# A change to a kernel

A Trainium2 kernel in raw Bass. Each change is traced through the code before it is run; then its result is given, and at the end why.

## The inputs

The reference program's inputs, by name, type and shape:

~~~text
x: float32 [32, 256, 128]
adj: float32 [32, 256, 256]
L0_gnn_w_se: float32 [3, 128]
L0_gnn_b_se: float32 [3]
L0_gnn_conv1_w: float32 [128, 128, 1]
L0_gnn_bn1_g: float32 [128]
L0_gnn_bn1_b: float32 [128]
L0_gnn_bn1_m: float32 [128]
L0_gnn_bn1_v: float32 [128]
L0_gnn_conv2_w: float32 [128, 128, 17]
L0_gnn_bn2_g: float32 [128]
L0_gnn_bn2_b: float32 [128]
L0_gnn_bn2_m: float32 [128]
L0_gnn_bn2_v: float32 [128]
L0_gnn_w_msg: float32 [128, 128]
L0_gnn_b_msg: float32 [128]
L0_gnn_w_ih: float32 [384, 256]
L0_gnn_b_ih: float32 [384]
L0_gnn_w_hh: float32 [384, 128]
L0_gnn_b_hh: float32 [384]
~~~

## The kernel

This version passes the check below. Parts that the changes do not touch are left out, as marked.

~~~python
from contextlib import ExitStack
import numpy as np
import concourse.bass as bass
from concourse import mybir
ALU = mybir.AluOpType
ACT = mybir.ActivationFunctionType
F32 = mybir.dt.float32
F32R = mybir.dt.float32r
P = 128
B = 32
N = 256
TAPS = 17
PAD = 8
EPS = 1e-5
GB = 8
NG = B // GB
C = GB * N
PH = 4
NI = N // PH
J = (N + 2 * PAD) // PH
JP = PAD // PH
CH = 512
NC = C // CH
MB = N // P
NB = CH // P
TG = TAPS // 4
SL = GB * J
QS = SL // NC
RUN = QS - 4 * JP
KIND = 16
Q = GB // 4
MW = P + 4
# ... lines 33 to 52 left out
def build(nc, xt_d, xn_d, adj_d, first_d, wsm_d, wcv_d, idn_d, bmsg_d, out_d):
    with ExitStack() as ctx:
        def sb(name, shape, dt=F32):
            return ctx.enter_context(nc.sbuf_tensor(name, shape, dt))
        def sem(name):
            return ctx.enter_context(nc.semaphore(name))
        x = sb("x", [P, C])
        xr = sb("xr", [P, 4, CH])
        xs, r = xr[:, 0:2, :], xr[:, 2:4, :]
        x_hi, x_lo = sb("x_hi", [P, C], F32R), sb("x_lo", [P, C], F32R)
        xn = sb("xn", [P, C // P, P])
        adj = sb("adj", [P, 2, 2, MB, N])
        H = sb("H", [P, PH, SL])
        EF = sb("EF", [P, 2, 10, QS])
        V_hi, V_lo = sb("V_hi", [P, NS, SL], F32R), sb("V_lo", [P, NS, SL], F32R)
        cw_hi = sb("cw_hi", [P, TAPS + NSUM * TG, P], F32R)
        cw_lo = sb("cw_lo", [P, TAPS + NSUM * TG, P], F32R)
        w_hl = sb("w_hl", [P, 2, NW, P], F32R)
# ... lines 71 to 77 stand in the diff
        sq3, sq, sqn = sb("sq3", [P, MB * 4, 3]), sb("sq", [P, MB * 4, 1]), sb("sqn", [P, MB * 4, 1])
        U = sb("U", [P, 2, MB, 4, 32], F32R)
        LR = sb("LR", [P, 2, N], F32R)
        msg = sb("msg", [P, GB, MB, P])
        m_hi, m_lo = sb("m_hi", [P, C], F32R), sb("m_lo", [P, C], F32R)
        c_hi, c_lo = sb("c_hi", [P, C], F32R), sb("c_lo", [P, C], F32R)
        ones_r, bmsg_r = m_hi[:, 0:P], m_hi[:, P:P + MW]
        z, hn = sb("z", [P, 2, CH]), sb("hn", [P, 2, CH])
        A = [z[:, 0], r[:, 0], z[:, 1], r[:, 1]]
        stats = first[:, 0:96].rearrange("p (n s) -> p n s", s=6)
        mv = first[:, 96:P].rearrange("p (n s) -> p n s", s=2)
        rstd = sb("rstd", [P, C // P])
        shift = sb("shift", [P, NC, NB])
        pconst = sb("pconst", [P, 5])
        ef = EF[:, :, :, :].rearrange("p u a b -> p (u a b)")
        P1_first = hn
        P1_later = ef[:, 2 * CH:4 * CH].rearrange("p (c n) -> p c n", c=2)
        S_later = [hn[:, 0, :]] + [ef[:, (j % 2) * CH:(j % 2 + 1) * CH] for j in (1, 2)]
        S_first = [x[:, CH:2 * CH], xr[:, 0], xr[:, 1]]
        E_all = ef[:, 0:4 * SL].rearrange("p (c j) -> p c j", c=4)
        F_one = ef[:, 4 * SL:5 * SL]
        w_rest = ef[:, 0:(NW - NF) * P]
        taps = xn
        tapsum = [x[:, i * CH:(i + 1) * CH].rearrange("p (g o) -> p g o", g=TG) for i in range(4)]
        tapsum.append(hn[:, 0, :].rearrange("p (g o) -> p g o", g=TG))
        last_tap = z[:, 1, 0:P].rearrange("p (g o) -> p g o", g=1)
        bmsg = z[0:2, 1, P:P + MW]
        w_hhr = z[:, 1, CH - P:CH]
        bank = [ctx.enter_context(nc.psum_tensor(f"bank{i}", [P, CH], F32)) for i in range(8)]
        conv1_bank = bank[0]
        msg_bank = [bank[1], bank[7]]
        lr_bank = [bank[6], bank[1]]
        turn_bank = [bank[6], bank[6], bank[6], bank[0]]
        turn_final_bank = [bank[0], bank[1]]
        r_bank, z_bank, in_bank, hn_bank = bank[2], bank[3], bank[4], bank[5]
        dist_bank = bank[2:6]
        nmp_bank = [bank[1], bank[0]]
        conv2_bank = [bank[6], bank[7]]
        conv1_first_bank = [bank[0], bank[2], bank[3], bank[4]]
        lr_first_bank = [bank[5], bank[0]]
        msg_first_bank = [bank[1], bank[0], bank[2], bank[3], bank[4], bank[5]]
        x_loaded = [sem(f"x_loaded{k}") for k in range(NC)]
        xs_loaded = [sem(f"xs_loaded{s}") for s in range(2)]
        xn_loaded = [sem(f"xn_loaded{k}") for k in range(NC)]
        adj_loaded = [sem(f"adj_loaded{s}") for s in range(2)]
        out_stored = [sem(f"out_stored{k}") for k in range(NC)]
        bias_loaded, taps_loaded = sem("bias_loaded"), sem("taps_loaded")
        first_loaded, gatesw_loaded = sem("first_loaded"), sem("gatesw_loaded")
        warm_ready = sem("warm_ready")
        pconst_ready, eps_added, pool_step = sem("pconst_ready"), sem("eps_added"), sem("pool_step")
        vec_ready, setup_step = sem("vec_ready"), sem("setup_step")
        whi_ready, small_ready, gatesw_ready = sem("whi_ready"), sem("small_ready"), sem("gatesw_ready")
        tapsum_ready, cwhi_ready, cw_ready = sem("tapsum_ready"), sem("cwhi_ready"), sem("cw_ready")
        xhi_ready, x_ready = sem("xhi_ready"), sem("x_ready")
        conv1_done, h_ready = sem("conv1_done"), sem("h_ready")
        rows_step, rows_ready = sem("rows_step"), sem("rows_ready")
        lr_done, lr_ready = sem("lr_done"), sem("lr_ready")
        msg_done, msg_ready = sem("msg_done"), sem("msg_ready")
        dist_done, exp_ready, a_ready = sem("dist_done"), sem("exp_ready"), sem("a_ready")
        nmp_done, mhi_ready, m_ready = sem("nmp_done"), sem("mhi_ready"), sem("m_ready")
        d_ready, vahi_ready, va_ready = sem("d_ready"), sem("vahi_ready"), sem("va_ready")
        h3hi_ready, h3_ready = sem("h3hi_ready"), sem("h3_ready")
# ... lines 140 to 145 stand in the diff
        conv2_done, s_ready, prod_used = sem("conv2_done"), sem("s_ready"), sem("prod_used")
        t_step, t_ready, chi_ready, c_ready = sem("t_step"), sem("t_ready"), sem("chi_ready"), sem("c_ready")
        gx_done, rhn_done, in_done, z_done = sem("gx_done"), sem("rhn_done"), sem("in_done"), sem("z_done")
        r_ready, hn_ready, z_ready, n_ready = sem("r_ready"), sem("hn_ready"), sem("z_ready"), sem("n_ready")
        gated_ready, narg_ready, diff_ready, f_ready = (
            sem("gated_ready"), sem("narg_ready"), sem("diff_ready"), sem("f_ready"))
        shift_ready, act_out_ready = sem("shift_ready"), sem("act_out_ready")
        turn_done, y_ready = sem("turn_done"), sem("y_ready")
        stats_ready, mv_ready, rstd_ready, out_ready = (
            sem("stats_ready"), sem("mv_ready"), sem("rstd_ready"), sem("out_ready"))
        block = ctx.enter_context(nc.Block())
        def chunk(t, k):
            return t[:, k * CH:(k + 1) * CH]
        def nodes(t, b, mb):
            return t[:, b * N + mb * P:b * N + (mb + 1) * P]
        def both_blocks(bank):
            return bank[:, 0:MB * MW].rearrange("p (m c) -> p m c", m=MB)
# ... lines 163 to 175 left out
        def _(sp):
            def load_x(g, k):
                sp.dma_start(chunk(x, k), xt_d[g, :, k * CH:(k + 1) * CH]).then_inc(x_loaded[k], 16)
            def load_xs(g, k):
                sp.dma_start(xs[:, k % 2], xt_d[g, :, k * CH:(k + 1) * CH]).then_inc(xs_loaded[k % 2], 16)
            def load_xn(g, k):
                sp.dma_start(xn[:, NB * k:NB * k + NB, :],
                             xn_d[g, :, NB * k:NB * k + NB, :]).then_inc(xn_loaded[k], 16)
            def load_adj(g, pair):
                sp.dma_start(adj[:, pair % 2], adj_d[g, pair]).then_inc(adj_loaded[pair % 2], 16)
            def store(g, k):
                sp.wait_ge(out_ready, 4 * g + k + 1)
                sp.dma_start(out_d[g, :, NB * k:NB * k + NB, :],
                             xn[:, NB * k:NB * k + NB, :]).then_inc(out_stored[k], 16)
            def store_last(g):
                def rows(a, b):
                    return out_d[g, :, a:b, :], xn[:, a:b, :]
                sp.wait_ge(out_ready, 4 * g + 1)
                sp.dma_start(*rows(0, NB)).then_inc(out_stored[0], 16)
                for k in (1, 2):
                    sp.wait_ge(act_out_ready, k)
# ... lines 197 to 205 stand in the diff
            sp.dma_start(first[:, :], first_d[:, :]).then_inc(first_loaded, 16)
            sp.dma_start(bmsg, bmsg_d[:, :]).then_inc(bias_loaded, 16)
            sp.dma_start(taps[:, :, :], wcv_d[:, 0:TAPS - 1, :]).then_inc(taps_loaded, 16)
            sp.dma_start(last_tap, wcv_d[:, TAPS - 1:TAPS, :]).then_inc(taps_loaded, 16)
            sp.dma_start(idn[:, :], idn_d[:, :]).then_inc(idn_loaded, 16)
            sp.dma_start(w_hhr, wsm_d[:, 0:P]).then_inc(hhr_loaded, 16)
            load_adj(0, 0)
            load_adj(0, 1)
            sp.wait_ge(cw_ready, 4)
            load_x(0, 0)
            load_x(0, 2)
            sp.wait_ge(prod_used, 2)
            load_x(0, 1)
            load_adj_late(0, 2)
            sp.wait_ge(cw_ready, 7)
            load_x(0, 3)
            sp.wait_ge(slot_diff, 4)
            sp.dma_start(w_rest, wsm_d[:, P:]).then_inc(gatesw_loaded, 16)
            load_adj_late(0, 3)
            sp.wait_ge(cw_ready, NP)
            for k in range(NC):
                load_xn(0, k)
            for s in range(2):
                sp.wait_ge(prod_used, 4 + 2 * s)
                load_xs(1, s)
            def group(g, more):
                for s in range(2):
                    sp.wait_ge(a_ready, 8 * g + 2 * s + 6)
                    load_adj(g + 1, s)
                for k in range(NC):
                    sp.wait_ge(diff_ready, 4 * g + k + 1)
                    load_x(g + 1, k)
                    if k < 2:
                        sp.wait_ge(msg_done, 8 * g + 2 * k + 10)
                        load_xs(g + 1, k + 2)
                if more:
                    for s in range(2):
                        sp.wait_ge(msg_done, 8 * g + 2 * s + 14)
# ... lines 244 to 248 left out
                for k in range(NC):
                    sp.wait_ge(out_stored[k], 16 * g + 16)
                    load_xn(g + 1, k)
            with sp.Fori(0, NG - 2) as g:
# ... lines 253 to 255 left out
            for k in range(NC):
                sp.wait_ge(out_stored[k], 16 * NG + (16 if k == NC - 1 else 0))
        @block.tensor
        def _(pe):
            def mm(out, lhs, rhs, start=False, stop=False):
                return nc.tensor.matmul(out, lhs, rhs, start=start, stop=stop, skip_group_check=True)
            def three(out, w_h, w_l, v_h, v_l, start, stop):
                mm(out, w_h, v_h, start=start)
                mm(out, w_h, v_l)
                return mm(out, w_l, v_h, stop=stop)
            def conv1_first(k):
                pe.wait_ge(xs_loaded[min(k, 1)], 16)
                mm(conv1_first_bank[k][:, :], w_first, xr[:, k], start=True, stop=True).then_inc(conv1_done, 1)
# ... lines 269 to 274 left out
            def spread(bank, cols, start):
                rows = bmsg_r[:, :].rearrange("p (o d) -> p o d", o=1).broadcast_to([P, cols // MW, MW])
                return mm(bank[:, 0:cols].rearrange("p (m c) -> p m c", c=MW), ones_r[:, :], rows, start=start)
            def messages(g, b, first=False):
# ... lines 279 to 284 left out
                bank, k = msg_first_bank[b % 6] if first else msg_bank[b % 2], b // 2
                out = both_blocks(bank)
                src = xr[:, k] if first else xs[:, k % 2]
                if first:
                    spread(bank, MB * MW, True)
                for mb in range(MB):
                    own = src.rearrange("p (n b) -> p b n", b=2)[:, b % 2, mb * P:(mb + 1) * P]
                    last = mm(out[:, mb], own, wm[:, :], stop=(mb == MB - 1))
# ... lines 293 to 296 left out
            def turn_rows(g, q, first=False):
# ... lines 298 to 301 left out
                for i in range(2):
                    for mb in range(MB):
                        last = nc.tensor.transpose(out[:, i * N + mb * P:i * N + (mb + 1) * P],
                                                   f32(U[:, i, mb]).rearrange("p b k -> p (b k)"), idn[:, :])
                last.then_inc(lr_done, 1)
            def distances(g, q, first=False):
# ... lines 308 to 313 left out
                for mb in range(MB):
                    for i in range(4):
                        rows = slice(32 * i, 32 * i + KIND)
                        last = mm(dist_bank[i][:, mb * N:(mb + 1) * N], LR[rows, 0, mb * P:(mb + 1) * P],
                                  LR[rows, 1, :], start=True, stop=True)
                        if mb == MB - 1:
                            last.then_inc(dist_done, 1)
            def gather(g, b, first):
# ... lines 322 to 325 left out
                elif b == 2:
                    if first:
                        pe.wait_ge(lr_ready, 2)
                    else:
                        pe.wait_ge(y_ready, 4 * g)
                elif b % 2 == 0:
                    pe.wait_ge(m_ready, 4 * g + pair - 1)
                for mb in range(MB):
                    last = mm(nmp_bank[pair % 2][:, :].rearrange("p (n b) -> p b n", b=2)[:, b % 2], msg[:, b, mb, :],
                              A[b % 4][:, mb * N:(mb + 1) * N], start=(b % 2 == 0 and mb == 0), stop=(mb == MB - 1))
                last.then_inc(nmp_done, 1)
            def conv2(g, n, first):
# ... lines 338 to 348 left out
                if n == 0 and not first:
                    pe.wait_ge(y_ready, 4 * g - 1)
# ... lines 351 to 364 left out
            def first_between(n):
# ... lines 366 to 369 left out
                elif n == 1:
                    pe.wait_ge(idn_loaded, 16)
# ... lines 372 to 407 left out
            def gates(g, k, last):
# ... lines 409 to 421 left out
                if k == NC - 1 and not last:
                    pe.wait_ge(y_ready, 4 * g + 2)
# ... lines 424 to 446 left out
            def turn(g, k, last):
# ... lines 448 to 450 left out
                elif k in (1, 2):
                    pe.wait_ge(y_ready, 4 * g + k)
                elif k == NC - 1 and not last:
                    pe.wait_ge(h_ready, 4 * g + 8)
                for j in range(NB):
                    turned = nc.tensor.transpose(turn_bank[k][:, j * P:(j + 1) * P],
                                                 r[:, k % 2, j * P:(j + 1) * P], idn[:, :])
                turned.then_inc(turn_done, 1)
            def gates_final(g):
                k = NC - 1
                xk, mk, ck = ((chunk(a, k), chunk(b, k)) for a, b in ((x_hi, x_lo), (m_hi, m_lo), (c_hi, c_lo)))
                def part(out, w, v, start=False, stop=False):
                    return three(out[:, :], w_hi[:, w, :], w_lo[:, w, :], v[0], v[1], start, stop)
                pe.wait_ge(r_ready, 4 * g + k)
                part(r_bank, HHR, xk, start=True)
                part(r_bank, IMR, mk)
                pe.wait_ge(hn_ready, 4 * g + k)
                part(hn_bank, HHN, xk, start=True, stop=True)
                part(r_bank, ICR, ck, stop=True).then_inc(rhn_done, 1)
                turn(g, k - 1, True)
                pe.wait_ge(narg_ready, 4 * g + k)
                part(in_bank, IMN, mk, start=True)
                part(in_bank, ICN, ck, stop=True).then_inc(in_done, 1)
                pe.wait_ge(z_ready, 4 * g + k)
                part(z_bank, HHZ, xk, start=True)
                part(z_bank, IMZ, mk)
# ... lines 477 to 487 stand in the diff
                    if last and k == NC - 1:
                        gates_final(g)
                        turn_final(g)
                    else:
                        gates(g, k, last)
                        if k >= 1:
                            turn(g, k - 1, last)
                    if not last:
                        messages(g + 1, 2 * k)
                        messages(g + 1, 2 * k + 1)
            def warm(n, blocks):
                rows = ones_r[:, :].rearrange("p (o d) -> p o d", o=1).broadcast_to([P, blocks, P])
                for _ in range(n):
                    mm(bank[7][:, 0:blocks * P], ones_r[:, :], rows, start=True, stop=True)
            pe.wait_ge(warm_ready, 2)
            warm(WARM[0], 4)
            pe.wait_ge(first_loaded, 16)
# ... lines 505 to 518 left out
        def _(act):
            def v(c):
                return vec[:, c:c + 1]
            def split_x(g, k, first):
                if first:
                    act.wait_ge(x_loaded[k], 16)
                    src = chunk(x, k)
                else:
                    act.wait_ge(xs_loaded[k % 2], 32 * g + 16 * (k // 2))
                    src = xs[:, k % 2]
                    act.wait_ge(gx_done, 4 * g + k - 3)
                nc.scalar.activation(chunk(x_hi, k), src, ACT.Copy).then_inc(xhi_ready, 1)
            def relu1(g, k, first=False):
                act.wait_ge(conv1_done, 4 * g + k + 1)
                src = (conv1_first_bank[k] if first else conv1_bank)[:, :].rearrange("p (c m) -> p c m", c=PH)
                dst = H[:, :, k * QS + 2 * JP:k * QS + 2 * JP + RUN]
                nc.scalar.activation(dst, src, ACT.Relu, bias=v(SH1), scale=v(SC1)).then_inc(h_ready, 1)
# ... lines 536 to 540 left out
            def set_bias(g, b):
# ... lines 542 to 545 left out
                rows = bias_rows[:, :].rearrange("p (o d) -> p o d", o=1).broadcast_to([P, MB, MW])
                nc.scalar.activation(both_blocks(msg_bank[b % 2]), rows, ACT.Copy).then_inc(bias_set, 1)
# ... lines 548 to 550 left out
            def operands(g, q, first=False):
# ... lines 552 to 554 left out
                src = (lr_first_bank if first else lr_bank)[q]
                nc.scalar.activation(LR[:, :, :], src[:, :].rearrange("p (i n) -> p i n", i=2),
# ... lines 557 to 572 left out
            def slot_high(slot, src, done, n):
                act.wait_ge(done, n)
                nc.scalar.activation(V_hi[:, slot, :], src, ACT.Copy).then_inc(slot_hi, 1)
# ... lines 576 to 579 left out
            def shared(g, j, first):
# ... lines 581 to 585 left out
                src, dst = conv2_bank[(3 * j) % 2][:, :], (S_first if first else S_later)[j]
                nc.scalar.activation(dst, src, ACT.Identity,
                                     bias=(v(SH2) if j == 0 else 0.0), scale=v(SC2)).then_inc(s_ready, 1)
# ... lines 589 to 633 left out
                weights(g, 6)
                shared(g, 2, first)
                relu2(g, 1)
                weights(g, 7)
                if first:
                    gates_hi()
                sums_hi(g, 2)
                if first:
                    split_x(0, 1, True)
                relu2(g, 2)
                if first:
                    split_x(0, 2, True)
                sums_hi(g, 3)
                relu2(g, 3)
                if first:
                    split_x(0, 3, True)
            def normalise(g, k, js=range(NB)):
# ... lines 651 to 657 stand in the diff
                for k in range(NC):
                    final = last and k == NC - 1
                    if not last:
                        split_x(g + 1, k, False)
                        if k == 0:
                            set_bias(g + 1, 0)
                        set_bias(g + 1, 2 * k + 1)
                        if k == NC - 1:
                            operands(g + 1, 0)
                    act.wait_ge(rhn_done, 4 * g + k + 1)
                    nc.scalar.activation(r[:, k % 2, :], r_bank[:, :], ACT.Tanh, bias=v(BR), scale=0.5).then_inc(r_ready, 1)
                    nc.scalar.activation(hn[:, k % 2, :], hn_bank[:, :], ACT.Identity, bias=v(BH),
                                         scale=0.5).then_inc(hn_ready, 1)
                    if not last and k in (1, 2):
                        late_hi(g + 1, k - 1)
                    if not last:
                        relu1(g + 1, k)
                        h3_hi(g + 1, k)
                    if not final:
                        act.wait_ge(z_done, 4 * g + k + 1)
                        nc.scalar.activation(z[:, k % 2, :], z_bank[:, :], ACT.Tanh, bias=v(BZ),
                                             scale=0.5).then_inc(z_ready, 1)
                    act.wait_ge(narg_ready, 4 * g + k + 1)
                    nc.scalar.activation(hn[:, k % 2, :], hn[:, k % 2, :], ACT.Tanh,
                                         bias=cst[:, BIN:BIN + 1]).then_inc(n_ready, 1)
                    if not last:
                        message(g + 1, 2 * k)
                        d_hi(g + 1, k)
                        if k < NC - 1:
                            set_bias(g + 1, 2 * k + 2)
                        message(g + 1, 2 * k + 1)
                    if final:
                        act.wait_ge(z_done, 4 * g + k + 1)
                        for h in range(2):
                            half = slice(h * N, (h + 1) * N)
                            nc.scalar.activation(z[:, k % 2, half], z_bank[:, half], ACT.Tanh, bias=v(BZ),
# ... lines 694 to 700 stand in the diff
            act.wait_ge(first_loaded, 16)
            nc.scalar.activation(w_hi[:, 0, :], w_first, ACT.Copy).then_inc(whi_ready, 1)
            sums = cw_hi[:, TAPS:, :].rearrange("p (s g) o -> p s g o", g=TG)
            def sum_hi(s):
                nc.scalar.activation(sums[:, s], tapsum[s], ACT.Copy).then_inc(cwhi_ready, 1)
            def tap_hi(f):
                dst, src = (t[:, 0:TAPS - 1, :].rearrange("p (g k) o -> p g k o", k=4)[:, :, f] for t in (cw_hi, taps))
                nc.scalar.activation(dst, src, ACT.Copy).then_inc(cwhi_ready, 1)
            def gates_hi():
                act.wait_ge(gatesw_loaded, 16)
                nc.scalar.activation(w_hi[:, NF:, :], w_rest.rearrange("p (a b) -> p a b", b=P),
                                     ACT.Copy).then_inc(whi_ready, 1)
            act.wait_ge(warm_ready, 3)
            act.wait_ge(bn1_ready, 1)
            relu1(0, 0, True)
            h3_hi(0, 0)
            for k in (1, 2, 3):
# ... lines 718 to 747 left out
        def _(pool):
            def rsqrt(dst, src, eps, n):
                shape = [P, dst.shape[1]]
                nc.gpsimd.tensor_tensor(dst, src, eps.broadcast_to(shape), ALU.add).then_inc(eps_added, 1)
                pool.wait_ge(eps_added, n)
                return nc.gpsimd.tensor_tensor(dst, dst, pconst[:, 2:3].broadcast_to(shape), ALU.pow)
# ... lines 754 to 757 left out
                nc.gpsimd.tensor_tensor(dst, a, b, op).then_inc(pool_step, 1)
                steps[0] += 1
                pool.wait_ge(pool_step, steps[0])
            for c, value in enumerate((EPS, 4.0 * EPS, -0.5, 0.5, -1.0)):
                nc.gpsimd.memset(pconst[:, c:c + 1], value).then_inc(pconst_ready, 1)
            pool.wait_ge(pconst_ready, 5)
            pool.wait_ge(first_loaded, 16)
            rsqrt(pair(vec, ISD1), pair(cst, V1), pconst[:, 0:1], 1).then_inc(eps_added, 1)
            pool.wait_ge(eps_added, 2)
            step(pair(vec, SC1), pair(vec, ISD1), pair(cst, G1), ALU.mult)
            step(pair(vec, TM1), pair(vec, SC1), pair(cst, M1), ALU.mult)
            nc.gpsimd.tensor_tensor(pair(vec, SH1), pair(cst, B1), pair(vec, TM1), ALU.subtract).then_inc(bn1_ready, 1)
            pool.wait_ge(bn1_ready, 1)
            half_c = pconst[:, 3:4]
            step(pair(vec, TM1), pair(cst, BIR), pair(cst, BHR), ALU.add)
            step(pair(vec, BR), pair(vec, TM1), half_c.broadcast_to([P, 2]), ALU.mult)
            nc.gpsimd.tensor_tensor(vec[:, BH:BH + 1], cst[:, BHN:BHN + 1], half_c, ALU.mult).then_inc(vec_ready, 1)
            def chunk_rstd(g, k):
# ... lines 776 to 786 stand in the diff
            def step(ins):
                steps[0] += 1
                ins.then_inc(setup_step, 1)
                dve.wait_ge(setup_step, steps[0])
            def v(c):
                return vec[:, c:c + 1]
            def con(c, n=P):
                return cst[0:n, c:c + 1]
            TT, TS, STT = nc.vector.tensor_tensor, nc.vector.tensor_scalar, nc.vector.scalar_tensor_tensor
            def setup_small():
                rows = H[:, :, :].rearrange("p c (k m) -> p (c k) m", k=NC)
                nc.vector.memset(f32(ones_r[:, :]), 0.0).then_inc(warm_ready, 1)
                dve.wait_ge(warm_ready, 1)
                nc.vector.memset(f32(ones_r[0:2, :]), 1.0).then_inc(warm_ready, 1)
                nc.vector.memset(rows[:, :, 0:2 * JP], 0.0)
                nc.vector.memset(rows[:, :, 2 * JP + RUN:QS], 0.0).then_inc(warm_ready, 1)
                nc.vector.memset(f32(U[:, :, :, :, :]), 0.0)
# ... lines 804 to 807 left out
                TT(w_lo[:, 0, :], w_first, f32(w_hi[:, 0, :]), ALU.subtract).then_inc(small_ready, 1)
            def setup_messages():
# ... lines 810 to 812 left out
                STT(bmsg_r[0:2, :], f32(bmsg_r[0:2, :]), con(KNM, 2), bmsg, ALU.mult,
                    ALU.add).then_inc(small_ready, 1)
            def setup_bias():
                dve.wait_ge(vec_ready, 1)
                step(TS(v(NSC2), v(SC2), -1.0, None, ALU.mult))
            def setup_sum(i, a, b):
                t = taps[:, :, :].rearrange("p (g k) o -> p g k o", k=4)
                return TT(tapsum[i], t[:, :, a, :], t[:, :, b, :], ALU.add)
            def setup_hhr_lo():
                dve.wait_ge(whi_ready, 2)
                TT(w_lo[:, 1, :], w_hhr, f32(w_hi[:, 1, :]), ALU.subtract).then_inc(hhr_ready, 1)
            def setup_gates_lo():
                dve.wait_ge(whi_ready, 3)
                TT(w_lo[:, NF:, :], w_rest.rearrange("p (a b) -> p a b", b=P), f32(w_hi[:, NF:, :]),
                   ALU.subtract).then_inc(gatesw_ready, 1)
            lo_sums, hi_sums = (c[:, TAPS:, :].rearrange("p (s g) o -> p s g o", g=TG) for c in (cw_lo, cw_hi))
            def setup_sum_lo(s, n):
                dve.wait_ge(cwhi_ready, n)
                return TT(lo_sums[:, s], tapsum[s], f32(hi_sums[:, s]), ALU.subtract)
            def setup_last_tap_lo(n):
                dve.wait_ge(cwhi_ready, n)
                return TT(cw_lo[:, TAPS - 1:TAPS, :], last_tap, f32(cw_hi[:, TAPS - 1:TAPS, :]),
                          ALU.subtract)
            def setup_tap_lo(f, n):
                dve.wait_ge(cwhi_ready, n)
                dst, src, hi = (t[:, 0:TAPS - 1, :].rearrange("p (g k) o -> p g k o", k=4)[:, :, f]
                                for t in (cw_lo, taps, cw_hi))
                return TT(dst, src, f32(hi), ALU.subtract)
            def split_x(g, k, first):
                dve.wait_ge(xhi_ready, 4 * g + k + 1)
                src = chunk(x, k) if first else xs[:, k % 2]
                TT(chunk(x_lo, k), src, f32(chunk(x_hi, k)), ALU.subtract).then_inc(x_ready, 1)
            def shifted(a, n, q):
                flat = H[:, :, :].rearrange("p a b -> p (a b)")
                at = a * SL + q * QS + 2
                return flat[:, at:at + n * SL].rearrange("p (a b) -> p a b", a=n)[:, :, 0:QS]
            def early_differences(g, k):
                dve.wait_ge(h_ready, 4 * g + k + 1)
                TT(EF[:, k % 2, 8, :], part(H, 2, k), part(H, 3, k), ALU.subtract)
                TT(EF[:, k % 2, 9, :], part(H, 3, k), shifted(0, 1, k)[:, 0], ALU.subtract).then_inc(d_ready, 1)
            def h3_lo(g, k):
                dve.wait_ge(h3hi_ready, 4 * g + k + 1)
                TT(part(V_lo, H3, k), part(H, 3, k), f32(part(V_hi, H3, k)), ALU.subtract).then_inc(h3_ready, 1)
            def d_lo(g, k):
                cols = slice(k * QS, (k + 1) * QS)
                dve.wait_ge(vahi_ready, 4 * g + k + 1)
                TT(V_lo[:, D2:D3 + 1, cols], EF[:, k % 2, 8:10, :], f32(V_hi[:, D2:D3 + 1, cols]),
                   ALU.subtract).then_inc(va_ready, 1)
            def slots_e_low():
                TT(E_all[:, 0:2], H[:, 0:2, :], H[:, 2:4, :], ALU.subtract).then_inc(elow_ready, 1)
            def slots_e_high():
                flat = H[:, :, :].rearrange("p a b -> p (a b)")
                TT(E_all[:, 2:4], H[:, 2:4, :], flat[:, 2:2 * SL + 2].rearrange("p (a b) -> p a b", a=2),
                   ALU.subtract).then_inc(ehigh_ready, 1)
            def slot_f(c, used):
# ... lines 868 to 872 left out
                TT(F_one, E_all[:, c], nxt, ALU.subtract).then_inc(slot_diff, 1)
            def slot_low(slot, src, n):
                dve.wait_ge(slot_hi, n)
                TT(V_lo[:, slot, :], src, f32(V_hi[:, slot, :]), ALU.subtract).then_inc(slot_lo, 1)
            def late_differences_e(g, k):
                cols = slice(k * QS, (k + 1) * QS)
                TT(EF[:, k % 2, 0:2, :], H[:, 0:2, cols], H[:, 2:4, cols], ALU.subtract)
                TT(EF[:, k % 2, 2:4, :], H[:, 2:4, cols], shifted(0, 2, k), ALU.subtract).then_inc(e_ready, 1)
            def late_differences_f(g, k):
                dve.wait_ge(e_ready, 4 * g + k - 3)
                first_e = EF[:, k % 2, :, :].rearrange("p a b -> p (a b)")[:, 2:QS + 2]
                TT(EF[:, k % 2, 7, :], EF[:, k % 2, 3, :], first_e, ALU.subtract)
                TT(EF[:, k % 2, 4:7, :], EF[:, k % 2, 0:3, :], EF[:, k % 2, 1:4, :], ALU.subtract).then_inc(ef_ready, 1)
            def late_lo(g, k):
                cols = slice(k * QS, (k + 1) * QS)
                dve.wait_ge(vbhi_ready, 4 * g + k - 3)
                TT(V_lo[:, F0:F3 + 1, cols], EF[:, k % 2, 4:8, :], f32(V_hi[:, F0:F3 + 1, cols]), ALU.subtract)
                TT(V_lo[:, E1:E3 + 1, cols], odd_e(k), f32(V_hi[:, E1:E3 + 1, cols]),
                   ALU.subtract).then_inc(vb_ready, 1)
            def rows(g, q, first=False):
                dve.wait_ge(msg_ready, 8 * g + 4 * q + 4)
                if not first or q == 1:
                    dve.wait_ge(lr_done, 2 * g + q)
                s = S[:, q].rearrange("p m b c -> p (m b) c")[:, :, 0:3]
                s2 = s.rearrange("p e (o c) -> p e o c", o=1).broadcast_to([P, MB * 4, 2, 3])
                left, right = (U[:, i].rearrange("p m b k -> p (m b) k") for i in range(2))
                hi, lo = (left[:, :, c:c + 6].rearrange("p e (o c) -> p e o c", o=2) for c in (0, 6))
                twice = right[:, :, 0:12].rearrange("p e (o h c) -> p e o h c", o=2, h=2)
                at = 6 * g + 3 * q
                nc.vector.tensor_copy(hi, s2)
                TT(sq3[:, :, :], s, s, ALU.mult).then_inc(rows_step, 1)
                dve.wait_ge(rows_step, at + 1)
                TT(lo, s2, f32(hi), ALU.subtract)
                TS(twice[:, :, :, 0, :], f32(hi), 2.0, None, ALU.mult)
                TT(sq[:, :, :], sq3[:, :, 0:1], sq3[:, :, 1:2], ALU.add).then_inc(rows_step, 1)
                dve.wait_ge(rows_step, at + 2)
                TS(twice[:, :, :, 1, :], f32(lo), 2.0, None, ALU.mult)
                for dst in (sqn[:, :, :], left[:, :, SQH:SQH + 1], right[:, :, SQH + 2:SQH + 3]):
                    last = STT(dst, sq[:, :, :], -1.0, sq3[:, :, 2:3], ALU.mult, ALU.subtract)
                last.then_inc(rows_step, 1)
                dve.wait_ge(rows_step, at + 3)
                TT(left[:, :, SQL:SQL + 1], sqn[:, :, :], f32(left[:, :, SQH:SQH + 1]), ALU.subtract)
                TT(right[:, :, SQL + 2:SQL + 3], sqn[:, :, :], f32(right[:, :, SQH + 2:SQH + 3]),
                   ALU.subtract).then_inc(rows_ready, 1)
            def mask(g, b):
# ... lines 918 to 920 left out
                TT(A[b % 4], A[b % 4], adj[:, b // 2 % 2, b % 2].rearrange("p m n -> p (m n)"),
                   ALU.mult).then_inc(a_ready, 1)
            def sums_lo(g, pair):
                dve.wait_ge(mhi_ready, 4 * g + pair + 1)
                TT(chunk(m_lo, pair), nmp_bank[pair % 2][:, :], f32(chunk(m_hi, pair)),
                   ALU.subtract).then_inc(m_ready, 1)
            def product(g, j, side, first):
# ... lines 928 to 934 left out
                src, shr = conv2_bank[n % 2][:, :], (S_first if first else S_later)[j]
                STT(dst, grid(src), v(NSC2 if side else SC2), grid(shr), ALU.mult, ALU.add).then_inc(prod_used, 1)
            def conv_sum(g, c, first):
# ... lines 938 to 940 left out
                if c < 2:
                    TT(t, p1, t, ALU.add).then_inc(t_step, 1)
                    dve.wait_ge(t_step, 4 * g + 2 * c + 1)
                    TT(t, t, phase(x, c), ALU.add).then_inc(t_ready, 1)
                    TT(p1, p1, phase(x, c + 2), ALU.add).then_inc(t_step, 1)
                else:
                    dve.wait_ge(t_step, 4 * g + 2 * (c - 2) + 2)
                    TT(t, p1, t, ALU.subtract).then_inc(t_ready, 1)
            def conv_lo(g, c):
                dve.wait_ge(chi_ready, 4 * g + c + 1)
                STT(phase(c_lo, c), inner(c), 0.0, f32(phase(c_hi, c)), ALU.max, ALU.subtract).then_inc(c_ready, 1)
            def node_rows(k):
                return xn[:, NB * k:NB * k + NB, :]
            def residual(g, k):
                dve.wait_ge(turn_done, 4 * g + k + 1)
                dve.wait_ge(xn_loaded[k], 16 * g + 16)
                STT(node_rows(k), node_rows(k), 4.0, turn_bank[k][:, :].rearrange("p (a d) -> p a d", a=NB), ALU.mult,
                    ALU.add).then_inc(y_ready, 1)
            def norm_stats(g, k):
                dve.wait_ge(y_ready, 4 * g + k + 1)
                for j in range(NB):
                    last = nc.vector.bn_stats(stats[:, NB * k + j, :], node_rows(k)[:, j, :])
                last.then_inc(stats_ready, 1)
            def norm_mean(k):
                for j in range(NB * k, NB * k + NB):
                    last = nc.vector.bn_aggr(mv[:, j, :], stats[:, j, :])
                last.then_inc(mv_ready, 1)
            def normalise(g, k, js=range(NB)):
                dve.wait_ge(rstd_ready, 4 * g + k + 1)
                for j in js:
                    y, n = node_rows(k)[:, j, :], NB * k + j
                    last = TS(y, y, mv[:, n, 0:1], rstd[:, n:n + 1], ALU.subtract, ALU.mult)
                last.then_inc(out_ready, 1)
            def norm_shift(g, k):
                at = slice(NB * k, NB * k + NB)
                dve.wait_ge(rstd_ready, 4 * g + k + 1)
                STT(shift[:, k, :], mv[:, at, 0], -1.0, rstd[:, at], ALU.mult, ALU.mult).then_inc(shift_ready, 1)
            def final_chunk(g):
                k = NC - 1
                rk, zk, hk = r[:, k % 2, :], z[:, k % 2, :], hn[:, k % 2, :]
                residual(g, k - 1)
                dve.wait_ge(r_ready, 4 * g + k + 1)
                dve.wait_ge(hn_ready, 4 * g + k + 1)
                STT(hk, rk, 1.0, hk, ALU.add, ALU.mult).then_inc(gated_ready, 1)
                dve.wait_ge(gated_ready, 4 * g + k + 1)
                dve.wait_ge(in_done, 4 * g + k + 1)
                TT(hk, hk, in_bank[:, :], ALU.add).then_inc(narg_ready, 1)
                norm_shift(g, k - 2)
                norm_stats(g, k - 1)
                dve.wait_ge(n_ready, 4 * g + k + 1)
                TT(rk, chunk(x, k), hk, ALU.subtract).then_inc(diff_ready, 1)
                dve.wait_ge(stats_ready, 4 * g + k)
                norm_mean(k - 1)
                dve.wait_ge(diff_ready, 4 * g + k + 1)
                for h in range(2):
                    half = slice(h * N, (h + 1) * N)
# ... lines 997 to 1018 stand in the diff
                        what(*args)
                def stats_done(k):
                    norm(lambda: dve.wait_ge(stats_ready, 4 * prev + k + 1))
                first = prev is None
                def late_differences(k):
                    late_differences_e(g, k)
                    late_differences_f(g, k)
                if not first:
                    rows(g, 1)
                if first:
                    rows(g, 0, first)
                    setup_hhr_lo()
                    slot_low(E1, E_all[:, 1], 1)
                    setup_sum_lo(0, 4).then_inc(cw_ready, 1)
                    slot_f(0, 0)
                    product(g, 0, 0, first)
                    rows(g, 1, first)
# ... lines 1036 to 1061 left out
                if not first:
# ... lines 1063 to 1077 left out
                    normalise(prev, 0)
                    normalise(prev, 1)
# ... lines 1080 to 1084 left out
                norm(normalise, prev, 2)
# ... lines 1086 to 1110 left out
                else:
                    normalise(prev, 3)
# ... lines 1113 to 1122 left out
            def gru_stage(g, last):
                for k in range(NC):
# ... lines 1125 to 1128 left out
                    if last and k == 2:
                        normalise(g, 0)
                    if not last and k == 0:
                        split_x(g + 1, 0, False)
                    if not last and k == 2:
                        rows(g + 1, 0)
                    dve.wait_ge(r_ready, 4 * g + k + 1)
                    dve.wait_ge(hn_ready, 4 * g + k + 1)
                    STT(hk, rk, 1.0, hk, ALU.add, ALU.mult).then_inc(gated_ready, 1)
# ... lines 1138 to 1144 left out
                    TT(hk, hk, in_bank[:, :], ALU.add).then_inc(narg_ready, 1)
# ... lines 1146 to 1151 left out
                    TT(rk, chunk(x, k), hk, ALU.subtract).then_inc(diff_ready, 1)
# ... lines 1153 to 1156 left out
                    STT(rk, zk, -1.0, rk, ALU.add, ALU.mult).then_inc(f_ready, 1)
# ... lines 1158 to 1173 left out
            TT(tapsum[4], tapsum[0], tapsum[3], ALU.add).then_inc(tapsum_ready, 1)
# ... lines 1175 to 1202 left out
    return negate, np.eye(P, dtype=np.float32)
def kernel(**inputs):
# ... lines 1205 to 1209 left out
    ap = adj.reshape(B, NI, PH, NI, PH).transpose(0, 2, 1, 4, 3).reshape(B, N, N)
# ... lines 1211 to 1219 left out
    negate, idn = constants()
    row = np.concatenate([a["b_msg"], a["b_se"], none[0]])
    arrays = {
        "xt": xp.reshape(NG, C, P).transpose(0, 2, 1),
        "xn": xp.reshape(NG, C // P, P, P).transpose(0, 2, 1, 3),
        "adj": ap.transpose(0, 2, 1).reshape(NG, 4, 2, MB, P, N).transpose(0, 1, 4, 2, 3, 5),
# ... lines 1226 to 1228 left out
        "idn": idn,
# ... lines 1230 to 1237 left out
    y = res.transpose(0, 2, 1, 3).reshape(NG, NC, PH, NI, 2, P).transpose(0, 1, 4, 3, 2, 5).reshape(B, N, P)
    return np.ascontiguousarray(y)
~~~

## The check

Each version is built for the chip and then run in the instruction-level simulator with its race detector on. The run must end, and the outputs must be finite and agree with the reference within bounds. A version can fail by a data race, a semaphore race, a deadlock, NaN or inf, wrong values, a read of memory that it has not written, or a refusal by the build. The simulator fills memory that was never written with NaN and refuses most reads of bytes that still belong to an earlier tile. The race detector takes semaphore waits and drains, with what follows from them, as order. Queue order serves between TensorE's matmuls and transposes, except in the row-tile case below; on another engine it does not order a compute instruction's write after an earlier compute instruction's read, whatever the distance. It also counts as data races, when nothing orders them, two engines on one PSUM bank and 32-partition quadrant, reads included; two matmuls from different row tiles of one tiling mode into one bank and quadrant; and two Pool instructions in which different Q7 cores both read or both write the same 16 partitions, the cores being counted from each operand's start partition. A wait on an engine's compute instruction covers its earlier compute instructions. Most reads of SBUF or PSUM bytes last written under another tensor's name are refused, padding included.

## Change 1, to the kernel above

~~~diff
--- before.py
+++ after.py
@@ -71,7 +71,7 @@
         w_hi, w_lo = w_hl[:, 0], w_hl[:, 1]
         first = sb("first", [P, P + MW + NPAR])
         w_first, wm, cst = first[:, 0:P], first[:, P:P + MW], first[:, P + MW:]
-        idn = sb("idn", [P, P])
+        idn, idn4 = sb("idn", [P, P]), sb("idn4", [P, P])
         vec = sb("vec", [P, NVEC])
         bias_rows = sb("bias_rows", [P, MW])
         S = sb("S", [P, Q, MB, 4, 4])
@@ -140,6 +140,7 @@
         bn1_ready, idn_loaded, hhr_ready = sem("bn1_ready"), sem("idn_loaded"), sem("hhr_ready")
         elow_ready, ehigh_ready = sem("elow_ready"), sem("ehigh_ready")
         hhr_loaded = sem("hhr_loaded")
+        idn4_ready, eps_ready = sem("idn4_ready"), sem("eps_ready")
         bias_spread, bias_kept, bias_set = sem("bias_spread"), sem("bias_kept"), sem("bias_set")
         e_ready, ef_ready, vbhi_ready, vb_ready = sem("e_ready"), sem("ef_ready"), sem("vbhi_ready"), sem("vb_ready")
         slot_diff, slot_hi, slot_lo = sem("slot_diff"), sem("slot_hi"), sem("slot_lo")
@@ -197,9 +198,9 @@
                     sp.dma_start(*rows(NB * k, NB * k + NB)).then_inc(out_stored[k], 16)
                 k = NC - 1
                 sp.wait_ge(out_ready, 4 * g + 2)
-                sp.dma_start(*rows(NB * k, NB * k + 2)).then_inc(out_stored[k], 16)
+                sp.dma_start(*rows(NB * k, NB * k + 3)).then_inc(out_stored[k], 16)
                 sp.wait_ge(act_out_ready, 3)
-                sp.dma_start(*rows(NB * k + 2, NB * k + NB)).then_inc(out_stored[k], 16)
+                sp.dma_start(*rows(NB * k + 3, NB * k + NB)).then_inc(out_stored[k], 16)
             def load_adj_late(g, pair):
                 sp.wait_ge(a_ready, 8 * g + 2 * pair - 2)
                 load_adj(g, pair)
@@ -477,11 +478,17 @@
                 part(z_bank, ICZ, ck, stop=True).then_inc(z_done, 1)
             def turn_final(g):
                 k = NC - 1
+                pe.wait_ge(idn4_ready, 1)
+                pe.wait_ge(xn_loaded[k], 16 * g + 16)
+                for h in range(2):
+                    for j in range(2 * h, 2 * h + 2):
+                        mm(turn_final_bank[h][:, j * P:(j + 1) * P], idn4[:, :], xn[:, NB * k + j, :],
+                           start=(j == 2 * h))
                 for h in range(2):
                     pe.wait_ge(f_ready, 4 * g + k + 1 + h)
                     for j in range(2 * h, 2 * h + 2):
-                        turned = nc.tensor.transpose(turn_final_bank[h][:, j * P:(j + 1) * P],
-                                                     r[:, k % 2, j * P:(j + 1) * P], idn[:, :])
+                        turned = mm(turn_final_bank[h][:, j * P:(j + 1) * P], r[:, k % 2, j * P:(j + 1) * P], idn[:, :],
+                                    stop=(j == 2 * h + 1))
                     turned.then_inc(turn_done, 1)
             def gru_stage(g, last):
                 for k in range(NC):
@@ -651,7 +658,8 @@
                 act.wait_ge(shift_ready, k)
                 for j in js:
                     n = NB * k + j
-                    last = nc.scalar.activation(xn[:, n, :], xn[:, n, :], ACT.Identity, bias=shift[:, k, j:j + 1],
+                    src = turn_final_bank[j // 2][:, j * P:(j + 1) * P] if k == NC - 1 else xn[:, n, :]
+                    last = nc.scalar.activation(xn[:, n, :], src, ACT.Identity, bias=shift[:, k, j:j + 1],
                                                 scale=rstd[:, n:n + 1])
                 last.then_inc(act_out_ready, 1)
             def gru_stage(g, last):
@@ -694,7 +702,7 @@
                                                  scale=0.5).then_inc(z_ready, 1)
                         normalise(g, 1)
                         normalise(g, 2)
-                        normalise(g, 3, (2, 3))
+                        normalise(g, 3, (3,))
             act.dma_start(xr[:, 0], xt_d[0, :, 0:CH]).then_inc(xs_loaded[0], 16)
             rest = xr[:, 1:4, :].rearrange("p k n -> p (k n)")
             act.dma_start(rest, xt_d[0, :, CH:]).then_inc(xs_loaded[1], 16)
@@ -776,11 +784,16 @@
                 pool.wait_ge(mv_ready, 4 * g + k + 1)
                 rsqrt(rstd[:, NB * k:NB * k + NB], mv[:, NB * k:NB * k + NB, 1], pconst[:, 1:2],
                       4 * g + k + 3).then_inc(rstd_ready, 1)
+            pool.wait_ge(idn_loaded, 16)
+            nc.gpsimd.tensor_scalar(idn4[:, :], idn[:, :], 4.0, None, ALU.mult).then_inc(idn4_ready, 1)
             with pool.Fori(0, NG - 1) as g:
                 for k in range(NC):
                     chunk_rstd(g, k)
-            for k in range(NC):
+            for k in range(NC - 1):
                 chunk_rstd(NG - 1, k)
+            pool.wait_ge(eps_ready, 1)
+            last = rstd[:, NB * (NC - 1):NB * NC]
+            nc.gpsimd.tensor_tensor(last, last, pconst[:, 2:3].broadcast_to([P, NB]), ALU.pow).then_inc(rstd_ready, 1)
         @block.vector
         def _(dve):
             steps = [0]
@@ -997,22 +1010,22 @@
                     dve.wait_ge(z_ready, 4 * g + k + 1 + h)
                     STT(rk[:, half], zk[:, half], -1.0, rk[:, half], ALU.add, ALU.mult).then_inc(f_ready, 1)
                 for h in range(2):
-                    rows = xn[:, NB * k + 2 * h:NB * k + 2 * h + 2, :]
                     dve.wait_ge(turn_done, 4 * g + k + 1 + h)
-                    if h == 0:
-                        dve.wait_ge(xn_loaded[k], 16 * g + 16)
-                    src = turn_final_bank[h][:, h * N:(h + 1) * N].rearrange("p (a d) -> p a d", a=2)
-                    STT(rows, rows, 4.0, src, ALU.mult, ALU.add).then_inc(y_ready, 1)
-                norm_shift(g, k - 1)
-                for h in range(2):
-                    dve.wait_ge(y_ready, 4 * g + k + 1 + h)
                     for j in range(2 * h, 2 * h + 2):
-                        last = nc.vector.bn_stats(stats[:, NB * k + j, :], node_rows(k)[:, j, :])
+                        last = nc.vector.bn_stats(stats[:, NB * k + j, :], turn_final_bank[h][:, j * P:(j + 1) * P])
                 last.then_inc(stats_ready, 1)
                 dve.wait_ge(stats_ready, 4 * g + k + 1)
                 norm_mean(k)
+                at = slice(NB * k, NB * k + NB)
+                dve.wait_ge(mv_ready, 4 * g + k + 1)
+                TS(rstd[:, at], mv[:, at, 1], 4.0 * EPS, None, ALU.add).then_inc(eps_ready, 1)
+                norm_shift(g, k - 1)
                 norm_shift(g, k)
-                normalise(g, k, (0, 1))
+                for j in range(3):
+                    n = NB * k + j
+                    last = TS(xn[:, n, :], turn_final_bank[j // 2][:, j * P:(j + 1) * P], mv[:, n, 0:1], rstd[:, n:n + 1],
+                              ALU.subtract, ALU.mult)
+                last.then_inc(out_ready, 1)
             def mix_stage(g, prev):
                 def norm(what, *args):
                     if prev is not None:
~~~

### Trace

1. Hunks, in order.
 - Allocation: adds `idn4`, an SBUF tensor `[P, P]` in fp32 (512 bytes per partition).
 - Semaphores: adds `idn4_ready` and `eps_ready`.
 - `store_last`: the split of chunk 3's rows moves from 2+2 to 3+1.
 - `turn_final` (PE): adds four matmuls, `idn4` by `xn`, into `turn_final_bank` = bank 0, bank 1. The transposes become accumulating matmuls, `r` by `idn`. It adds waits on `idn4_ready` and `xn_loaded[3]`.
 - ACT `normalise`: for k = 3 the source becomes `turn_final_bank[j // 2]`.
 - ACT call: `js` shrinks from (2, 3) to (3,).
 - Pool: writes `idn4`. The last chunk's rstd becomes one `pow` after `eps_ready`.
 - DVE `final_chunk`: the residual STT into `xn` goes. `bn_stats` reads banks 0 and 1, DVE adds eps into `rstd`, and rows 0 to 2 are normalised from PSUM into `xn`.

2. `idn4`: who writes it before the PE reads it? Pool does `pool.wait_ge(idn_loaded, 16)`, then `nc.gpsimd.tensor_scalar(idn4[:, :], idn[:, :], 4.0, ...)` with `.then_inc(idn4_ready, 1)`. SP issues the `idn` load at the start, behind no wait on Pool. The PE has `pe.wait_ge(idn4_ready, 1)`. Both operands are SBUF, so Pool may touch them. Input and output start at the same partition, so each core keeps to its own 16. This is ordered, with no cycle.

3. Arithmetic of the accumulation. The stationary operand is `idn4` and the moving one is `xn[:, 12 + j, :]`, so the result is 4·xn. The second matmul takes `r` as lhsT and `idn` as rhs, giving r transposed. The sum is what the removed STT formed, 4·xn plus the turned r.
 Flags for bank 0: j = 0 has start, j = 1 has none. Then r for j = 0 and j = 1 has none, with stop on j = 1. The Trainium skill's PSUM page says `first_mm` clears the written bits of the whole bank over the written quadrants, and a later matmul without it overwrites where the bit is clear and adds where it is set. So j = 1 overwrites columns 128 to 255 with its 4·xn, and both r matmuls add. Bank 1 goes the same way with j = 2, 3. Each region is 128 fp32 columns inside one bank. All operands are fp32 SBUF, and the output is fp32 PSUM. Values come out right.

4. Are banks 0 and 1 free at the earlier time? The new matmuls follow the z part of `gates_final`, before f_ready. In the last group, `turn` for k = 0..2 uses bank 6, and the gates use banks 2 to 5. The work of `messages(g + 1, ...)`, `set_bias` and `relu1(g + 1, ...)` sits under `not last`. The last readers are then `sums_lo` for pairs 2 and 3 (bank 1 and bank 0) and the ACT high halves before them. `gates_final` itself reads `mk`, including `m_lo` of chunk 3, which `sums_lo` writes with `m_ready`. The wait on `m_ready` for it is on a line left out, but `gates_final` has none of its own, so it lies earlier on the PE. Those reads are ended before the new writes.

5. `xn` read by the PE: g = 3 gives `xn_loaded[3]` ≥ 64, four loads of 16 each, so full. The later writes of `xn` rows 12 to 15 by DVE and ACT must follow these reads. The DVE waits `turn_done` 4g+4 and 4g+5, whose matmuls come after the reads in PE order, so the wait covers them. ACT gets this through `shift_ready`, which the DVE increments after those waits. This closes.

6. Counts at g = 3. `turn_done`: chunks 0 to 2 bring it to 15, the halves to 16 and 17. The DVE waits 16 + h, so it matches. `y_ready` loses its last two increments, and the removed block took along the waits 4g+k+1+h. The printed PE waits on `y_ready` above chunk 2 are under `not last` or belong to the next group. `out_ready`: `normalise(g, 0)` gives 13, the final rows give 14, and `store_last` waits 13 and 14. The 14 comes after rows 0 to 2, matching the first store of three rows. `act_out_ready` 3 covers row 3. `out_stored[3]` still gets two stores.

7. Rstd chain. Could it lock? The DVE waits `mv_ready` 16, writes `rstd[12:16]` with eps added, increments `eps_ready`, and then `norm_shift(g, 2)` waits `rstd_ready` 15. Pool gives 15 from `chunk_rstd(3, 2)`, fed by `norm_mean(2)` earlier in the same function. Pool next waits `eps_ready` 1, applies pow in place, and gives 16. `norm_shift(g, 3)` then runs, and the DVE reads of `rstd` after it are covered by that wait. No cycle, and the value equals the old 4·EPS path (`pconst[:, 1:2]`).

8. Reads of the final banks after the statistics. Which engines touch bank 1, and when? The DVE loop is `for j in range(3)` with `turn_final_bank[j // 2]`: j = 0 and 1 read bank 0, and j = 2 reads bank 1, columns 256 to 383. ACT runs `normalise(g, 3, (3,))`: j // 2 = 1, so it reads bank 1, columns 384 to 511. All 128 partitions are taken by both, so every quadrant is shared.

9. Is there an order between those two reads? ACT's only printed gate is `act.wait_ge(shift_ready, k)` with k = 3. The increments are `norm_shift(g, 1)`, `norm_shift(g, k - 1)` and `norm_shift(g, k)`, so 3 is reached when `norm_shift(g, 3)` ends. On the DVE, the three TS instructions follow that instruction. The ACT read therefore has the DVE's `bn_stats` before it, but not the TS of j = 2. In the other direction, the DVE waits on nothing of ACT's after `norm_shift(g, 3)`: the loop has no wait at all, and `out_ready` is incremented only after it and read by SP. So the two reads are concurrent in every schedule's ordering.

10. Does disjointness of columns save them? The Trainium skill's PSUM page says a collision goes by bank and 32-partition quadrant, with ScalarE reading beside VectorE reading included, and disjoint columns do not help. The check counts reads too. Before the change ACT read `xn` in SBUF here, so the hazard is new. The row split 3 + 1 puts j = 2 and j = 3 of one bank on two engines.

11. Remaining: the DVE's TS has one PSUM tensor input and two `[P, 1]` SBUF scalars, which is legal. The `bn_stats` of bank 0 beside the PE's writes of bank 1 concerns different banks. The `bn_stats` of bank 1 waits for `turn_done` 17. No further fault.

12. Weighing: values, counts and waits hold, and no deadlock shows. The one fault is step 9's unordered pair on bank 1, ACT's `activation` of j = 3 against DVE's TS of j = 2. It does not depend on schedule, since no semaphore links them. The forecast is a data race reported as a PSUM bank conflict near the kernel's end.

Verdict before the run: it fails with a data race (chance of passing: 4 in 100).

### Result

The version failed with a data race.

~~~text
PsumBankConflict: PSUM bank conflict (core 0): Activation READ(bank1) and the earlier DVE READ(bank1) both use PSUM bank 1, partitions 0-31, and nothing orders them: the earlier instruction is DVE instruction #668 and engine Activation is only synchronized with DVE instructions through #665.
Prior Instruction I-2408 : DVE TensorScalarPtr out=[dt.float32@xn_set+1792:[[2048, 128], [1, 128]]] in=[dt.float32@bank1_set+256:[[512, 128], [1, 128]], dt.float32@first_set+124:[[275, 128], [1, 1]], dt.float32@rstd_set+14:[[16, 128], [1, 1]]] op0=AluOpType.subtract reverse0=False op1=AluOpType.mult reverse1=False apply_transpose=False is_tensor_scalar_addr=False is_scalar_tensor_tensor=False is_tensor_tensor_scan=False negate_second_output=False  update:S[out_ready]++1
Current Instruction I-1602 : ACT Activation wait:S[shift_ready]>=3 out=[dt.float32@xn_set+1920:[[2048, 128], [1, 128]]] in=[dt.float32@bank1_set+384:[[512, 128], [1, 128]], dt.float32@shift_set+15:[[16, 128], [1, 1]], dt.float32@rstd_set+15:[[16, 128], [1, 1]], 0] func=ActivationFunctionType.Identity  update:S[act_out_ready]++1
~~~

## Trying a fix

Step 9 found this fault. DVE #668 is the TS of j = 2 (`bank1_set+256`, `xn_set+1792`); Activation reads `bank1_set+384` for j = 3. Its `S[shift_ready]>=3` reaches only DVE #665, `norm_shift(g, k)`, so #668 is left unordered. ACT needs a wait on that TS.

~~~diff
--- before.py
+++ after.py
@@ -656,5 +656,5 @@
                     split_x(0, 3, True)
             def normalise(g, k, js=range(NB)):
-                act.wait_ge(shift_ready, k)
+                act.wait_ge(shift_ready, k + 1 if k == NC - 1 else k)
                 for j in js:
                     n = NB * k + j
@@ -1022,8 +1022,10 @@
                 norm_shift(g, k - 1)
                 norm_shift(g, k)
-                for j in range(3):
+                for j in (2, 0, 1):
                     n = NB * k + j
                     last = TS(xn[:, n, :], turn_final_bank[j // 2][:, j * P:(j + 1) * P], mv[:, n, 0:1], rstd[:, n:n + 1],
                               ALU.subtract, ALU.mult)
+                    if j == 2:
+                        last.then_inc(shift_ready, 1)
                 last.then_inc(out_ready, 1)
             def mix_stage(g, prev):
~~~

The TS of j = 2 now comes first and raises `shift_ready` to 4, for which ACT waits before reading bank 1. DVE then touches only bank 0, and `out_ready` still follows all three rows. The waits for 1 and 2 stay, and DVE waits on nothing of ACT's afterwards, so no cycle arises. All increments of `shift_ready` come from DVE. The remaining risk is a later fault, such as a numeric bound, that the stop had hidden. Chance of passing: 92 in 100.

The patched version passed the check.

The run confirms that raising `shift_ready` to 4 after the TS of j = 2 orders the two reads of bank 1; the patched version was not run on a chip. The patch cures the fault and keeps the 3 + 1 split. It gives up only the overlap of ACT's row with that TS, since j = 0 and 1 read bank 0. An ACT wait for `out_ready` at 14 would also serve, but would order ACT behind those two as well.

## Why change 1 failed

The deciding rule is the check's, which counts two engines on one PSUM bank and quadrant, reads included. The Trainium skill's PSUM page states the same for the chip, where such an overlap is an error with mostly wrong data; whether these two reads overlap in time there is not run. Before the change both engines took these rows from `xn` in SBUF, where no bank rule applies.

The trace in hindsight. The forecast before the first run was right, and steps 8 and 9 decided it: they gave the columns that each engine reads in bank 1 and showed that `shift_ready` at 3 covers only what precedes the TS.

Recounted for g = 3: `turn_done` 15, 16, 17; `out_ready` 13 and 14; `rstd_ready` 15 and 16; `xn_loaded` 64. In the patched version `shift_ready` goes on to 4, and ACT waits for 1, 2 and 4.

Step 4 rested on a left-out line, the PE's wait on `m_ready`. The patched version keeps the early matmuls into banks 0 and 1 and passes, so their freedom is settled for the simulator. The accumulation of step 3, left as it was, passes too.

To carry over. When a final step is moved from SBUF rows to PSUM and its rows are split between VectorE and ScalarE, list the bank and quadrants each engine reads or writes, and check whether the other still touches the same bank and quadrant after the increment that the one waits on. That wait does not cover such an access, so something else must order it.
